# A change to a kernel

A Trainium2 kernel in raw Bass. Each change is traced through the code before it is run; then its result is given, and at the end why.

## The inputs

The reference program's inputs, by name, type and shape:

~~~text
x: float32 [16, 128, 512]
ctx_2048: float32 [16, 128, 512]
itok_B_779_1933: int32 [16]
L0_ffn_gate_w: float32 [8, 512]
L0_ffn_w1: float32 [8, 1024, 512]
L0_ffn_w2: float32 [8, 512, 1024]
L0_ffn_w3: float32 [8, 1024, 512]
~~~

## The kernel

This version passes the check below. Parts that the changes do not touch are left out, as marked.

~~~python
from contextlib import ExitStack
import numpy as np
import concourse.bass as bass
from concourse import mybir
ALU = mybir.AluOpType
ACT = mybir.ActivationFunctionType
F32 = mybir.dt.float32
BF16 = mybir.dt.bfloat16
I32 = mybir.dt.int32
U32 = mybir.dt.uint32
AX_X = mybir.AxisListType.X
P = 128
LOOP_FIRST, LOOP_LAST = 2, 6
LEAD = 4
ENGINE_STEPS = {"prep": 10, "keys": 4, "z": 4, "route_a": 6, "route_b": 5}
class Batch:
    def __init__(self, pair, parity, low, high):
        self.pair, self.parity = pair, parity
        self.low, self.high = low, high
    @property
    def n(self):
        return self.pair * 2 + self.parity
    def plus(self, k):
        p = self.parity + k
        return Batch(self.pair + p // 2, p % 2, self.low + k, self.high + k)
    def within(self, first, last):
        inside = first <= self.low and self.high <= last
        assert inside or self.high < first or self.low > last
        return inside
class Steps:
    def __init__(self, wait, sem, index, each):
        self.wait, self.sem, self.index, self.each, self.done = wait, sem, index, each, 0
    def step(self, instruction):
        self.done += 1
        instruction.then_inc(self.sem, 1)
        self.wait(self.sem, self.index * self.each + self.done)
    def end(self):
        assert self.done == self.each, (self.done, self.each)
def build(nc, x, ctx_kv, lengths, wpack, gate_t, out):
    B, HD, L = x.shape
    LK = ctx_kv.shape[2]
    H = 8
    DH = HD // H
    E, _, WLEN = wpack.shape
    D = L
    I = WLEN // (3 * D // P)
    KD, KI = D // P, I // P
    assert WLEN == KD * I * 2 + KI * D and HD == P and L == LK == 512
    SCALE = 1.0 / (64 ** 0.5 * float(np.log(20)))
    EPS = 1e-5
    TOK = B * P
    REG = TOK + P
    T = (2 * TOK + E * (P - 1)) // P
    SURE = 2 * TOK // P
    CH = 1024
    NCH = WLEN // CH
    CH2 = 2 * CH
    NCH2 = WLEN // CH2
    KROWS, MROW = 6 * DH, 6 * DH
    pd = nc.dram_tensor("parts_dram", [B, 2, P, 6, L], BF16, kind="Internal").ap()
    zs = nc.dram_tensor("slots_dram", [E * REG, D], F32, kind="Internal").ap()
    ys = nc.dram_tensor("expert_out_dram", [T * P, D], F32, kind="Internal").ap()
    sums_dram = nc.dram_tensor("sums_dram", [B, H, L], F32, kind="Internal").ap()
    recips_dram = nc.dram_tensor("recips_dram", [B, H, L], F32, kind="Internal").ap()
    maxima_dram = nc.dram_tensor("maxima_dram", [B, 2, H * L], BF16, kind="Internal").ap()
    with ExitStack() as cx:
        def sb(name, shape, dt):
            return cx.enter_context(nc.sbuf_tensor(name, shape, dt))
        def pb(name, shape, dt=F32):
            return cx.enter_context(nc.psum_tensor(name, shape, dt))
        def sem(name):
            return cx.enter_context(nc.semaphore(name))
        xres = sb("xres", [P, B, L], F32)
        W = sb("W", [P, 2 * 2 * WLEN], BF16)
        stage = sb("stage", [P, 2, CH], F32)
        ident = sb("ident", [P, P], F32)
        numbers = sb("numbers", [P, E], F32)
        first_rows = sb("first_rows", [P, E], F32)
# ... lines 79 to 84 left out
        U = sb("U", [P, 11264], F32)
        qs = U[:, 0:4096].bitcast(BF16).rearrange("p (b h q) -> p b h q", b=2, h=H)
        parts = U[:, 4096:7168].bitcast(BF16).rearrange("p (b c q) -> p b c q", b=2, c=6)
        vt = U[:, 7168:9216].rearrange("p (b k h c) -> p b k h c", b=2, k=4, h=H)
        cin = U[:, 9216:10240].rearrange("p (b k) -> p b k", b=2)
# ... lines 90 to 93 left out
        us = sb("us", [P, L], F32)
# ... lines 95 to 98 left out
        selu = sb("selu", [P, 2, P], F32)
        selb = sb("selb", [8, P], F32)
# ... lines 101 to 103 left out
        nm = sb("nm", [P, 2, P], F32)
# ... lines 105 to 122 left out
        mask_sum = sb("mask_sum", [P, E], BF16)
        ltri = sb("ltri", [P, P], BF16)
        onesb = sb("onesb", [P, P], BF16)
        idx = sb("idx", [P, 2, 2], I32)
        tio_i = sb("tio_i", [P, T + 1], I32)
        tio = sb("tio", [P, 2, T + 1], F32)
        upto = sb("upto", [P, E, E], F32)
        tab = sb("tab", [P, 4, T + 1], I32)
        etab = sb("etab", [P, 2, E], I32)
# ... lines 132 to 137 left out
        k3 = U[:, 7936:7936 + E * B].rearrange("p (e k) -> p e k", k=B)
        tiles, cum, tbase, base, delta, zero_rows, total = (small[:, n * E:(n + 1) * E] for n in range(7))
        expt, row_t = small[:, 128:128 + T], small[:, 192:192 + T]
        at_base = small[:, 256:256 + 2 * B]
        xrow = U[:, 0:1024].rearrange("p (b d) -> p b d", b=2)
        xT = U[:, 1024:2048].bitcast(BF16).rearrange("p (b s k t) -> p b s k t", b=2, s=2, k=KD)
        act_g = U[:, 2048:3072]
        hbuf = U[:, 3072:4096]
        hT = U[:, 4096:6144].bitcast(BF16).rearrange("p (b s k t) -> p b s k t", b=2, s=2, k=KI)
        yb = U[:, 6144:7168].rearrange("p (b d) -> p b d", b=2)
        stage2 = U[:, 7168:11264].rearrange("p (b c) -> p b c", b=2)
        gb = U[:, 7168:11264].rearrange("p (b a d) -> p b a d", b=4, a=2)
        sc = [pb(f"scores{i}", [P, 512]) for i in range(2)]
        p1 = [pb(f"rows{i}", [P, 1024]) for i in range(2)]
        ob = pb("heads_out", [P, 512])
        misc = pb("misc", [P, 512])
        up = [[p1[0][:, 0:512], p1[1][:, 0:512]], [p1[0][:, 512:1024], p1[1][:, 512:1024]]]
        hTp = [sc[0], sc[1]]
        names = """setup numbered consts rows_set gate_in len_in ln_ready sb_ready chain table_chain prep_steps keys_steps z_steps
            route_a_steps route_b_steps queries_out keys_out sums_out rec_out m_out den_in rec_in m_in cv_in p1_ready p1_used scores_ready
            exp_done pv_done og_ready vt_ps vt_ready u_ready us_ready r_ready t_ready x1_ready x1_kept zt_ps zt_ready
            gate_ready gate_used mask_ready rank_ready rank_used idx_ready rec_ready st1_steps
            st2_steps st1_ready st2_ready prep_done z_ready mt_ready m_steps m_ready chunk_steps chunk2_steps w_ready
            tab_ready zero_out tiles_done xt_ps xt_hi xt_lo up_ready silu_done h_ready ht_ps ht_hi ht_lo
            yb_ready pool_held dve_held sp_held gexp_ready gate_w_ready comb_steps comb_done out_done attn_done routed cnt_ready zero_ready tables_done cv_zero table_prep""".split()
        S = {n: sem(n) for n in names}
        loads = [sem(f"loads{i}") for i in range(2)]
        st_in = [[sem(f"stack{i}{j}") for j in range(2)] for i in range(2)]
        slots_out = [sem(f"slots_out{i}") for i in range(2)]
        w_in = [sem(f"w_in{i}") for i in range(2)]
        w2_in = [sem(f"w2_in{i}") for i in range(2)]
        xrow_in = [sem(f"xrow_in{i}") for i in range(2)]
        y_out = [sem(f"y_out{i}") for i in range(2)]
        g_in = [sem(f"g_in{i}") for i in range(4)]
        def slots(engine, body):
            for b in range(-3, 2 * LOOP_FIRST):
                body(Batch(b // 2, b % 2, b, b))
            with engine.Fori(LOOP_FIRST, LOOP_LAST) as i:
                for par in range(2):
                    body(Batch(i, par, 2 * LOOP_FIRST + par, 2 * LOOP_LAST - 2 + par))
            for b in range(2 * LOOP_LAST, B + 2):
                body(Batch(b // 2, b % 2, b, b))
        N_CONST = 10
        block = cx.enter_context(nc.Block())
        @block.sync
        def _(sp):
            sp.dma_start(len_i[:, :], lengths.partition_broadcast(P)).then_inc(S["len_in"], 16)
            sp.dma_start(gw[:, :, :], gate_t.rearrange("(k p) e -> p k e", p=P)).then_inc(S["gate_in"], 16)
            def reload(b, half_h):
                heads = slice(4 * half_h, 4 * half_h + 4)
                for n, stacked in enumerate((qs, ks)):
                    sp.dma_start(stacked[0:KROWS, b.parity, heads, :],
                                 pd[bass.ds(b.n, 1), n, 4 * DH * half_h:4 * DH * (half_h + 1)].rearrange(
                                     "o (h d) c q -> (o d c) h q", h=4)).then_inc(st_in[b.parity][half_h], 16)
            def store_parts(b, n):
                dst = pd[bass.ds(b.n, 1), n].rearrange("o p c q -> (o p) c q")
                src = parts[:, b.parity]
                for first, count, part in ((0, 3, 0), (3, 2, 1), (5, 1, 2)):
                    values = src[:, 0:count, :] if n == 0 else \
                        src[:, 3 + part:4 + part, :].to_broadcast([P, count, L])
                    sp.dma_start(dst[:, first:first + count, :], values).then_inc(S[("queries_out", "keys_out")[n]], 16)
            def slot(b):
# ... lines 200 to 205 left out
                if lb.within(0, B - 1):
                    if b.within(-1, B):
                        sp.wait_ge(S["keys_steps"], (b.n + 2) * ENGINE_STEPS["keys"])
                    sp.dma_start(xres[:, bass.ds(lb.n, 1), :], x[bass.ds(lb.n, 1)].rearrange("o p q -> p o q")) \
                        .then_inc(loads[lb.parity], 16)
                    sp.dma_start(cin[:, lb.parity, :], ctx_kv[bass.ds(lb.n, 1)].rearrange("o p q -> p (o q)")) \
                        .then_inc(loads[lb.parity], 16)
                pv, pbt = b.plus(-1), b.plus(2)
                behind, ahead2 = pv.within(0, B - 1), pbt.within(0, B - 1)
                if ahead2:
                    sp.wait_ge(S["keys_steps"], (b.n + 3) * ENGINE_STEPS["keys"])
                    store_parts(pbt, 1)
                if behind:
# ... lines 219 to 225 left out
                if ahead2:
                    sp.wait_ge(S["prep_done"], b.n + 3)
                    sp.nop().then_inc(S["sp_held"], 1)
                    store_parts(pbt, 0)
                if behind:
# ... lines 231 to 233 left out
                if ahead2:
                    sp.wait_ge(S["keys_out"], b.n * 48 + 144)
                    sp.nop().then_inc(S["sp_held"], 1)
                    sp.wait_ge(S["queries_out"], b.n * 48 + 144)
                    sp.nop().then_inc(S["sp_held"], 1)
                    if b.within(0, B - 1):
                        sp.wait_ge(S["scores_ready"], b.n * 32 + 16)
                    reload(pbt, 0)
                if behind:
                    sp.wait_ge(S["rec_out"], b.n * 16)
                    sp.nop().then_inc(S["sp_held"], 1)
                    if b.within(2, B):
                        sp.wait_ge(S["r_ready"], b.n - 1)
# ... lines 247 to 271 left out
            def load_tile(t, par):
                r = sp.value_load(tab[0:1, 0, bass.ds(t, 1)], min_val=0, max_val=E * REG - P)
                sp.dma_start(xrow[:, par, :], zs[bass.ds(r, P), :]).then_inc(xrow_in[par], 16)
            def store_tile(t, par):
                sp.wait_ge(S["yb_ready"], t + 1)
                sp.dma_start(ys[bass.ds(t * P, P), :], yb[:, par, :]).then_inc(y_out[par], 16)
# ... lines 278 to 282 left out
                    load_tile(i * 2 + par + 2, par)
                    store_tile(i * 2 + par, par)
            sp.wait_ge(S["xt_ps"], T - 2)
            load_tile(T - 1, 0)
            store_tile(T - 3, 0)
            store_tile(T - 2, 1)
            store_tile(T - 1, 0)
            with sp.Fori(0, B) as b:
                sp.wait_ge(S["comb_done"], b + 1)
                sp.dma_start(out[bass.ds(b, 1)].rearrange("o p d -> p o d"), xres[:, bass.ds(b, 1), :]) \
                    .then_inc(S["out_done"], 16)
            sp.wait_ge(S["out_done"], 16 * B)
        @block.gpsimd
        def _(pool):
            g = nc.gpsimd
            def hold(semaphore, value):
                pool.wait_ge(semaphore, value)
                g.nop().then_inc(S["pool_held"], 1)
            k = S["setup"]
            g.memset(ident[:, :], 0.0).then_inc(k, 1)
            g.memset(selu[:, :, :], 0.0).then_inc(k, 1)
            g.memset(selb[:, :], 0.0).then_inc(k, 1)
            g.memset(ltri[:, :], 1.0).then_inc(k, 1)
            g.memset(vt, 0.0).then_inc(k, 1)
            hold(k, 5)
            c = S["consts"]
            g.affine_select(out=ident[:, :], in_=ident[:, :], compare_op=ALU.not_equal, fill=1.0, base=0,
                            pattern=[[-1, P]], channel_multiplier=1).then_inc(c, 1)
            for gr in range(2):
                v = selu[:, gr, :].rearrange("p (h d) -> p h d", h=H)
                g.affine_select(out=v, in_=v, compare_op=ALU.not_equal, fill=1.0, base=128 * gr,
                                pattern=[[-32, H], [-1, DH]], channel_multiplier=1).then_inc(c, 1)
            v = selb[:, :].rearrange("p (h d) -> p h d", h=H)
            g.affine_select(out=v, in_=v, compare_op=ALU.not_equal, fill=1.0, base=0,
                            pattern=[[-1, H], [0, DH]], channel_multiplier=1).then_inc(c, 1)
            g.affine_select(out=ltri[:, :], in_=ltri[:, :], compare_op=ALU.is_gt, fill=0.0, base=0,
                            pattern=[[1, P]], channel_multiplier=-1).then_inc(c, 1)
            g.memset(onesb[:, :], 1.0).then_inc(c, 1)
            g.memset(vt[:, :, :, :, DH:DH + 1], 1.0).then_inc(c, 1)
            g.memset(nm[:, :, :], 0.0).then_inc(c, 1)
            g.memset(mhalf[:, :], -0.5).then_inc(c, 1)
            g.memset(zero[:, :], 0.0).then_inc(c, 1)
            g.iota(tio_i[:, :], pattern=[[1, T + 1]], base=0, channel_multiplier=0).then_inc(S["numbered"], 1)
            hold(c, N_CONST)
            def high_low(steps, dst_hi, dst_lo, src, tmp=None, moving=False):
                if moving:
                    steps.step(g.tensor_tensor(dst_hi, src, zero[:, :].to_broadcast(src.shape), ALU.add))
                else:
                    steps.step(g.tensor_scalar(dst_hi, src, 1.0, 0.0, ALU.mult, ALU.add))
                steps.step(g.tensor_tensor(tmp if tmp is not None else dst_lo, src, dst_hi, ALU.subtract))
            def split_chunk(n, n_pair, par):
                steps = Steps(hold, S["chunk_steps"], n, 2)
                hold(w_in[par], n_pair * 16 + 16)
                col = n * CH
                high_low(steps, W[:, bass.ds(col, CH)], W[:, bass.ds(col + WLEN, CH)], stage[:, par, :], moving=True)
                steps.end()
            def slot(b):
                pbt = b.plus(2)
                if pbt.within(0, B - 1):
                    st = Steps(hold, S["prep_steps"], pbt.n, ENGINE_STEPS["prep"])
                    hold(S["st1_ready"], b.n + 3)
                    if pbt.within(0, 0):
                        hold(S["sb_ready"], 1)
                    if pbt.within(2, B - 1):
                        hold(S["queries_out"], b.n * 48 + 48)
                    mean, var = mv1[:, pbt.parity, 0:1], mv1[:, pbt.parity, 1:2]
                    st.step(g.tensor_scalar(psc[:, 0:1], var, EPS, 1.0, ALU.add, ALU.mult))
                    st.step(g.tensor_tensor(psc[:, 1:2], psc[:, 0:1], mhalf[:, :], ALU.pow))
                    st.step(g.tensor_tensor(psc[:, 2:3], psc[:, 1:2], sb_col[:, bass.ds(pbt.n, 1)], ALU.mult))
                    st.step(g.tensor_scalar(psc[:, 3:4], mean, -1.0, 0.0, ALU.mult, ALU.add))
                    st.step(g.tensor_tensor(norm[:, :], xres[:, bass.ds(pbt.n, 1), :].rearrange("p o q -> p (o q)"),
                                            psc[:, 3:4].to_broadcast([P, L]), ALU.add))
                    st.step(g.tensor_scalar(norm[:, :], norm[:, :], psc[:, 2:3], 0.0, ALU.mult, ALU.add))
                    pt = parts[:, pbt.parity]
                    high_low(st, pt[:, 0, :], None, norm[:, :], rest[:, :])
                    high_low(st, pt[:, 1, :], pt[:, 2, :], rest[:, :])
                    st.end()
                    g.nop().then_inc(S["prep_done"], 1)
                if b.within(1, 1):
                    for n in range(2):
                        pool.dma_start(stage[:, n, :], wpack[0, :, n * CH:(n + 1) * CH]).then_inc(w_in[n], 16)
                if b.within(2, 1 + NCH):
                    n = b.n - 2
                    split_chunk(n, b.pair - 1, b.parity)
                    if b.within(2, NCH - 1):
                        pool.dma_start(stage[:, b.parity, :], wpack[0, :, bass.ds((n + 2) * CH, CH)]) \
                            .then_inc(w_in[b.parity], 16)
                    if b.within(1 + NCH, 1 + NCH):
                        g.nop().then_inc(S["w_ready"], 1)
                pv2 = b.plus(-2)
                if pv2.within(0, B - 1):
                    hold(S["idx_ready"], b.n - 1)
                    for a in range(2):
                        pool.indirect_dma_start(
                            out=zs[:, :], out_offset=bass.IndirectOffsetOnAxis(ap=idx[:, b.parity, a:a + 1], axis=0),
                            in_=z[:, b.parity, :], in_offset=None).then_inc(slots_out[b.parity], 16)
                lb = b.plus(3)
                if lb.within(0, B - 1):
                    st = Steps(hold, S["keys_steps"], lb.n, ENGINE_STEPS["keys"])
                    hold(loads[lb.parity], lb.pair * 32 + 32)
                    if lb.within(2, B - 1):
                        hold(S["keys_out"], b.n * 48 + 96)
                    pt = parts[:, lb.parity]
                    high_low(st, pt[:, 3, :], None, cin[:, lb.parity, :], rest[:, :])
                    high_low(st, pt[:, 4, :], pt[:, 5, :], rest[:, :])
                    st.end()
                pv = b.plus(-1)
                if pv.within(0, B - 1):
                    hold(S["t_ready"], b.n)
                    if pv.within(1, B - 1):
                        hold(S["x1_kept"], b.n - 1)
                    xr = xres[:, bass.ds(pv.n, 1), :].rearrange("p o q -> p (o q)")
                    g.tensor_tensor(x1[:, :], xr, tb[:, :], ALU.add).then_inc(S["x1_ready"], 1)
                    hold(S["st2_ready"], b.n)
                    st = Steps(hold, S["z_steps"], pv.n, ENGINE_STEPS["z"])
                    if pv.within(2, B - 1):
                        hold(S["zt_ps"], b.n - 2)
                        hold(slots_out[pv.parity], pv.pair * 32)
                    st.step(g.tensor_scalar(zsc[:, 0:1], mv2[:, 1:2], EPS, 1.0, ALU.add, ALU.mult))
                    st.step(g.tensor_tensor(zsc[:, 1:2], zsc[:, 0:1], mhalf[:, :], ALU.pow))
                    st.step(g.tensor_scalar(zsc[:, 2:3], mv2[:, 0:1], -1.0, 0.0, ALU.mult, ALU.add))
                    st.step(g.tensor_scalar(z[:, pv.parity, :], x1[:, :], zsc[:, 2:3], zsc[:, 1:2], ALU.add, ALU.mult))
                    st.end()
                    g.nop().then_inc(S["z_ready"], 1)
            slots(pool, slot)
            def expert(e, e_par):
                def load(ch):
                    pool.dma_start(stage2[:, ch % 2, :], wpack[bass.ds(e, 1), :, ch * CH2:(ch + 1) * CH2].rearrange(
                        "o p c -> p (o c)")).then_inc(w2_in[ch % 2], 16)
                for ch in range(2):
                    load(ch)
                for ch in range(NCH2):
                    steps = Steps(hold, S["chunk2_steps"], (e - 1) * NCH2 + ch, 2)
                    hold(w2_in[ch % 2], (e - 1) * (8 * NCH2) + (16 * (ch // 2) + 16))
                    col = e_par * half + ch * CH2
                    high_low(steps, W[:, col:col + CH2], W[:, col + WLEN:col + WLEN + CH2], stage2[:, ch % 2, :])
                    steps.end()
                    if ch + 2 < NCH2:
                        load(ch + 2)
                g.nop().then_inc(S["w_ready"], 1)
            hold(S["attn_done"], 1)
            hold(S["tables_done"], 1)
            expert(1, 1)
            with pool.Fori(1, E // 2) as i:
                for par in range(2):
                    e = i * 2 + par
                    last = pool.value_load(etab[0:1, 1, bass.ds(e - 2, 1)], min_val=1, max_val=T + 1)
                    hold(S["tiles_done"], last)
                    expert(e, par)
            hold(y_out[0], 16 * ((T + 1) // 2))
            hold(y_out[1], 16 * (T // 2))
            def gather(b, r):
                for a in range(2):
                    pool.indirect_dma_start(
                        out=gb[:, r, a, :], out_offset=None, in_=ys[:, :],
                        in_offset=bass.IndirectOffsetOnAxis(ap=fidx[:, b, a:a + 1], axis=0)) \
                        .then_inc(g_in[r], 16)
            for b in range(B):
                if b >= 4:
                    hold(S["comb_done"], b - 3)
                gather(b, b % 4)
        @block.scalar
        def _(act):
            s = nc.scalar
            act.wait_ge(S["len_in"], 16)
            s.activation(len_f[:, :], len_i[:, :], ACT.Copy).then_inc(S["ln_ready"], 1)
            act.wait_ge(S["ln_ready"], 1)
            s.activation(sb_col[:, :], len_f[:, :], ACT.Ln).then_inc(S["ln_ready"], 1)
            def slot(b):
                nb, pv, pv2 = b.plus(1), b.plus(-1), b.plus(-2)
                full, behind = b.within(0, B - 1), pv.within(0, B - 1)
                def exps(w, us_):
                    if not full:
                        return
                    for u in us_:
                        j, kk = u // 2, u % 2
                        if u == 0 and (w >= 2 or b.within(1, B - 1)):
                            act.wait_ge(S["pv_done"], b.n * 4 + (w - 1))
                        act.wait_ge(S["scores_ready"], b.n * 32 + (8 * w + u + 1))
                        s.activation(probs[:, w % 2, j, kk, :], sc[u % 2][:, :], ACT.Exp) \
                            .then_inc(S["exp_done"], 1)
                def take_out(bb, gr):
                    act.wait_ge(S["pv_done"], bb.n * 4 + 2 * gr + 2)
                    if bb.within(1, B - 1):
                        act.wait_ge(S["u_ready"], bb.n)
                        act.wait_ge(S["sums_out"], bb.n * 32)
                    s.activation(og[:, gr, :], ob[:, :], ACT.Copy).then_inc(S["og_ready"], 1)
                exps(0, range(0, 3))
                if pv2.within(0, B - 1):
# ... lines 472 to 485 left out
                if pv.within(0, B - 1):
                    act.wait_ge(S["u_ready"], b.n)
                    if pv.within(1, B - 1):
                        act.wait_ge(S["t_ready"], b.n - 1)
                    s.activation(us[:, :], misc[:, :], ACT.Copy).then_inc(S["us_ready"], 1)
                exps(1, range(4, 8))
                exps(2, range(6))
# ... lines 493 to 506 left out
            for e in range(1, E, 2):
                r = act.value_load(etab[0:1, 0, e:e + 1], min_val=0, max_val=E * REG - P)
                act.dma_start(zs[bass.ds(r, P), :], cv[:, :]).then_inc(S["zero_out"], 16)
            s.activation(len_f[:, 0:1], zero[:, :], ACT.Silu).then_inc(S["table_prep"], 1)
            def x_high(t, par):
                act.wait_ge(S["xt_ps"], t + 1)
                s.activation(xT[:, par, 0], misc[:, :].rearrange("p (k t) -> p k t", k=KD), ACT.Copy) \
                    .then_inc(S["xt_hi"], 1)
            def tile(t, par, first=False, last=False):
                if not first:
                    act.wait_ge(S["h_ready"], t * 2)
                for n in range(2):
                    act.wait_ge(S["up_ready"], t * 2 + n + 1)
                    s.activation(act_g[:, n * 512:(n + 1) * 512], up[n][0], ACT.Silu).then_inc(S["silu_done"], 1)
                if not last:
                    x_high(t + 1, 1 - par)
                act.wait_ge(S["ht_ps"], t + 1)
                for n in range(2):
                    s.activation(hT[:, par, 0, 4 * n:4 * n + 4, :], hTp[n][:, :].rearrange("p (k t) -> p k t", k=4),
                                 ACT.Copy).then_inc(S["ht_hi"], 1)
            x_high(0, 0)
            tile(0, 0, first=True)
            with act.Fori(0, (T - 3) // 2) as i:
                tile(i * 2 + 1, 1)
                tile(i * 2 + 2, 0)
            tile(T - 2, 1)
            tile(T - 1, 0, last=True)
        @block.vector
        def _(dve):
            v = nc.vector
            dve.wait_ge(S["ln_ready"], 2)
            v.tensor_scalar(sb_col[:, :], sb_col[:, :], SCALE, None, ALU.mult).then_inc(S["sb_ready"], 1)
            dve.wait_ge(S["consts"], N_CONST)
            st = Steps(dve.wait_ge, S["table_chain"], 0, 5)
            dve.wait_ge(S["numbered"], 1)
            st.step(v.tensor_copy(tio[:, 0, :], tio_i[:, :]))
            st.step(v.tensor_copy(numbers[:, :], tio_i[:, 0:E]))
            st.step(v.tensor_scalar(first_rows[:, :], numbers[:, :], float(REG), None, ALU.mult))
            st.step(v.tensor_scalar(tio[:, 1, :], tio[:, 0, :], float(P), None, ALU.mult))
            st.step(v.tensor_tensor(upto[:, :, :], numbers[:, :].unsqueeze(2).to_broadcast([P, E, E]),
                                    numbers[:, :].unsqueeze(1).to_broadcast([P, E, E]), ALU.is_ge))
            st.end()
            def set_rows():
                v.memset(mask_sum[:, :], 0.0).then_inc(S["rows_set"], 1)
                v.memset(ks[96:128], 0.0).then_inc(S["rows_set"], 1)
                v.memset(qs[96:128], 0.0).then_inc(S["rows_set"], 1)
                dve.wait_ge(S["rows_set"], 3)
                v.memset(ks[96:98], 1.0).then_inc(S["rows_set"], 1)
                dve.wait_ge(S["rows_set"], 4)
            def slot(b):
                nb, pv, pv2, ahead2 = b.plus(1), b.plus(-1), b.plus(-2), b.plus(2)
                def maxima(ks_):
                    for i in ks_:
                        k = (i + LEAD) % 16
                        bb = nb if i + LEAD < 16 else ahead2
                        if not bb.within(0, B - 1):
                            continue
                        if k == 0 and bb.within(2, B - 1):
                            dve.wait_ge(S["mt_ready"], bb.n - 1)
                        dve.wait_ge(S["p1_ready"], bb.n * 16 + (k + 1))
                        v.tensor_reduce(nm[:, bb.parity, 2 * k:2 * k + 2],
                                        p1[k % 2][:, :].rearrange("p (c k) -> p c k", c=2), AX_X, ALU.max,
                                        negate=True).then_inc(S["p1_used"], 1)
                routes = pv2.within(0, B - 1)
                maxima(range(0, 2))
                if routes:
                    a_steps = Steps(dve.wait_ge, S["route_a_steps"], pv2.n, ENGINE_STEPS["route_a"])
                    dve.wait_ge(S["gate_ready"], b.n - 1)
                    two = experts2[:, bass.ds(pv2.n, 1), :].rearrange("p o a -> p (o a)")
                    v.nop().then_inc(S["dve_held"], 1)
                    a_steps.step(v.max(sorted8[:, :], misc[:, 0:E]))
                    v.nop().then_inc(S["dve_held"], 1)
                    a_steps.step(v.max_index(order8[:, :], sorted8[:, :], misc[:, 0:E]))
                    v.nop().then_inc(S["gate_used"], 1)
                maxima(range(2, 3))
                if routes:
# ... lines 583 to 588 left out
                    a_steps.end()
                    v.nop().then_inc(S["mask_ready"], 1)
                maxima(range(3, 7))
                if pv.within(0, B - 1):
# ... lines 593 to 597 left out
                if routes:
                    b_steps = Steps(dve.wait_ge, S["route_b_steps"], pv2.n, ENGINE_STEPS["route_b"])
                    dve.wait_ge(S["rank_ready"], b.n - 1)
                    b_steps.step(v.tensor_tensor(place[:, 2, :], misc[:, 0:E], first_rows[:, :], ALU.add))
                    v.nop().then_inc(S["rank_used"], 1)
                    b_steps.step(v.tensor_tensor(mask_sum[:, :], mask_sum[:, :], maskb[:, :], ALU.add))
                    b_steps.step(v.tensor_tensor(place[:, 0:2, :], masks[:, :, :],
                                                 place[:, 2, :].unsqueeze(1).to_broadcast([P, 2, E]), ALU.mult))
                maxima(range(8, 9))
                if routes:
                    row = rows[:, bass.ds(pv2.n, 1), :].rearrange("p o a -> p (o a)")
                    b_steps.step(v.tensor_reduce(row, place[:, 0:2, :], AX_X, ALU.add))
                    if b.within(4, B + 1):
                        dve.wait_ge(slots_out[pv2.parity], pv2.pair * 32)
                    v.nop().then_inc(S["dve_held"], 1)
                    b_steps.step(v.tensor_copy(idx[:, b.parity, :], row))
                    b_steps.end()
                    v.nop().then_inc(S["idx_ready"], 1)
                maxima(range(9, 10))
                lb = b.plus(3)
                if lb.within(0, B - 1):
                    dve.wait_ge(loads[lb.parity], lb.pair * 32 + 32)
                    if lb.within(2, B - 1):
                        dve.wait_ge(S["prep_done"], b.n + 2)
                    if lb.within(1, B - 1):
                        dve.wait_ge(S["st1_ready"], b.n + 3)
                    v.bn_stats(st1[:, :], xres[:, bass.ds(lb.n, 1), :].rearrange("p o q -> p (o q)")) \
                        .then_inc(S["st1_steps"], 1)
                    dve.wait_ge(S["st1_steps"], b.n + 4)
                    v.nop().then_inc(S["dve_held"], 1)
                    v.bn_aggr(mv1[:, lb.parity, :], st1[:, :]).then_inc(S["st1_ready"], 1)
                if b.within(-2, -2):
                    set_rows()
                maxima(range(10, 12))
                if nb.within(0, B - 1):
                    dve.wait_ge(S["mt_ready"], b.n + 2)
                    if nb.within(1, B - 1):
                        dve.wait_ge(S["m_out"], b.n * 16 + 16)
                    v.tensor_copy(mrow[:, 0, :], misc[0:32, 0:P]).then_inc(S["m_steps"], 1)
                    dve.wait_ge(S["m_steps"], b.n + 2)
                    v.tensor_tensor(mrow[:, 1, :], misc[0:32, 0:P], mrow[:, 0, :], ALU.subtract) \
                        .then_inc(S["m_ready"], 1)
                maxima(range(12, 13))
                if pv.within(0, B - 1):
                    dve.wait_ge(S["r_ready"], b.n)
                    dve.wait_ge(S["us_ready"], b.n)
                    if pv.within(1, B - 1):
                        dve.wait_ge(S["x1_ready"], b.n - 1)
                    v.tensor_tensor(tb[:, :], misc[:, :], us[:, :], ALU.mult).then_inc(S["t_ready"], 1)
                maxima(range(13, 15))
                if pv.within(0, B - 1):
# ... lines 649 to 654 left out
                    if pv.within(1, B - 1):
                        dve.wait_ge(S["z_ready"], b.n - 1)
                    v.nop().then_inc(S["dve_held"], 1)
                    v.bn_aggr(mv2[:, :], st2[:, :]).then_inc(S["st2_ready"], 1)
                maxima(range(15, 16))
                if b.within(B, B):
                    v.memset(cv[:, :], 0.0).then_inc(S["cv_zero"], 1)
            slots(dve, slot)
            st = Steps(dve.wait_ge, S["table_chain"], 1, 5)
            link = st.step
            dve.wait_ge(S["pv_done"], 4 * B)
            link(v.tensor_tensor(gexp[:, :].unsqueeze(2), scores2[:, :, 1:2], scores2[:, :, 0:1], ALU.subtract))
            v.nop().then_inc(S["routed"], 1)
            link(v.tensor_tensor(c3, numbers[:, :].unsqueeze(1).to_broadcast([P, 2 * B, E]),
                                 experts2[:, :, :].rearrange("p b a -> p (b a)").unsqueeze(2).to_broadcast([P, 2 * B, E]), ALU.is_equal))
# ... lines 670 to 672 left out
            link(v.tensor_copy(etab[:, 0, :], zero_rows))
            v.nop().then_inc(S["zero_ready"], 1)
            link(v.tensor_tensor(k3, cnt.unsqueeze(2).to_broadcast([P, E, B]),
                                 tio[:, 1, 0:B].unsqueeze(1).to_broadcast([P, E, B]), ALU.is_gt))
# ... lines 677 to 691 left out
            link(v.tensor_scalar(tab[:, 3, :], tio[:, 0, :], cum[:, E - 1:E], None, ALU.is_le))
            v.nop().then_inc(S["tab_ready"], 1)
            link(v.tensor_tensor(tbase, cum, tiles, ALU.subtract))
            link(v.scalar_tensor_tensor(base, tbase, -float(P), first_rows[:, :], ALU.mult, ALU.add))
            link(v.tensor_tensor(c3, c3, base.unsqueeze(1).to_broadcast([P, 2 * B, E]), ALU.mult))
            link(v.tensor_reduce(at_base, c3, AX_X, ALU.add))
            link(v.tensor_tensor(fidx[:, :, :], rows[:, :, :], at_base.rearrange("p (b a) -> p b a", a=2), ALU.subtract))
            v.nop().then_inc(S["tables_done"], 1)
            dve.wait_ge(S["gexp_ready"], 1)
            link(v.tensor_scalar(gate[:, 1, :], gexp[:, :], 1.0, None, ALU.add))
            link(v.reciprocal(gate[:, 0, :], gate[:, 1, :]))
            link(v.tensor_tensor(gate[:, 1, :], gexp[:, :], gate[:, 0, :], ALU.mult))
            def x_low(t, par):
                dve.wait_ge(S["xt_hi"], t + 1)
                v.tensor_tensor(xT[:, par, 1], misc[:, :].rearrange("p (k t) -> p k t", k=KD), xT[:, par, 0],
                                ALU.subtract).then_inc(S["xt_lo"], 1)
            def take_y(t, par, early=False):
                dve.wait_ge(S["tiles_done"], t + 2)
                if not early:
                    dve.wait_ge(y_out[par], (t - par) * 8)
                v.tensor_copy(yb[:, par, :], ob[:, :]).then_inc(S["yb_ready"], 1)
            def tile(t, par, first=False, last=False, early=False):
                if not first:
                    dve.wait_ge(S["ht_ps"], t)
                for n in range(2):
                    dve.wait_ge(S["silu_done"], t * 2 + n + 1)
                    v.tensor_tensor(hbuf[:, n * 512:(n + 1) * 512], up[n][1], act_g[:, n * 512:(n + 1) * 512],
                                    ALU.mult).then_inc(S["h_ready"], 1)
                if not last:
                    x_low(t + 1, 1 - par)
                if not first:
                    take_y(t - 1, 1 - par, early)
                for n in range(2):
                    dve.wait_ge(S["ht_hi"], t * 2 + n + 1)
                    v.tensor_tensor(hT[:, par, 1, 4 * n:4 * n + 4, :], hTp[n][:, :].rearrange("p (k t) -> p k t", k=4),
                                    hT[:, par, 0, 4 * n:4 * n + 4, :], ALU.subtract).then_inc(S["ht_lo"], 1)
            x_low(0, 0)
            tile(0, 0, first=True)
# ... lines 730 to 736 left out
            take_y(T - 1, 0)
            v.nop().then_inc(S["comb_steps"], 1)
            with dve.Fori(0, B // 4) as i:
                for r in range(4):
# ... lines 741 to 749 left out
        def _(pe):
            m = nc.tensor
            pe.wait_ge(S["consts"], N_CONST)
            pe.wait_ge(S["rows_set"], 4)
            pe.wait_ge(S["gate_in"], 16)
            def slot(b):
                nb, pv, pv2 = b.plus(1), b.plus(-1), b.plus(-2)
# ... lines 757 to 773 left out
                def score(w, u):
                    j, kk = u // 2, u % 2
                    h, kc = 4 * (w // 2) + j, 2 * (w % 2) + kk
                    if w == 0 and u == 0:
                        pe.wait_ge(S["m_in"], b.n * 16 + 16)
                    if w or u >= 2 or b.within(1, B - 1):
                        pe.wait_ge(S["exp_done"], b.n * 32 + (8 * w + u - 1))
                    m.matmul(sc[u % 2][:, :], ks[:, b.parity, h, kc * P:(kc + 1) * P], qs[:, b.parity, h, :],
                             start=True, stop=True).then_inc(S["scores_ready"], 1)
# ... lines 783 to 797 left out
                for w in range(4):
                    for u in range(8):
# ... lines 800 to 847 left out
                        if (w, u) == (3, 0) and ahead:
                            pe.wait_ge(S["p1_used"], b.n * 16 + 32)
                            if reader:
                                pe.wait_ge(*reader)
                            m.transpose(misc[:, 0:P], nm[:, nb.parity, :], ident[:, :]).then_inc(S["mt_ready"], 1)
                            reader = (S["m_ready"], b.n + 2)
                        if (w, u) == (3, 1) and behind:
                            pe.wait_ge(S["rec_in"], b.n * 16)
                            if reader:
                                pe.wait_ge(*reader)
                            m.matmul(misc[:, :], selb[:, :], r8[:, :], start=True, stop=True).then_inc(S["r_ready"], 1)
                            reader = (S["t_ready"], b.n)
            slots(pe, slot)
            pe.wait_ge(S["og_ready"], 2 * B)
            m.nop().then_inc(S["attn_done"], 1)
            pe.wait_ge(S["rank_used"], B)
            pe.wait_ge(S["route_b_steps"], ENGINE_STEPS["route_b"] * B)
            m.matmul(misc[:, 0:E], onesb[:, :], mask_sum[:, :], start=True, stop=True).then_inc(S["cnt_ready"], 1)
            pe.wait_ge(S["tab_ready"], 1)
            m.nop().then_inc(S["tiles_done"], 1)
            def x_tile(t, par, first=False):
                pe.wait_ge(xrow_in[par], (t - par) * 8 + 16)
                if not first:
                    pe.wait_ge(S["xt_lo"], t)
                for k in range(KD):
                    ins = m.transpose(misc[:, k * P:(k + 1) * P], xrow[:, par, k * P:(k + 1) * P], ident[:, :])
                ins.then_inc(S["xt_ps"], 1)
            def split_products(bank, stat, w_off, n_chunks, stride, col):
                for k in range(n_chunks):
                    for n, (s_part, w_part) in enumerate(((0, 0), (0, 1), (1, 0))):
                        at_w = w_off + (w_part * WLEN + col + k * stride)
                        ins = m.matmul(bank, stat[:, s_part, k, :], W[:, bass.ds(at_w, 512)],
                                       start=(k == 0 and n == 0), stop=(k == n_chunks - 1 and n == 2))
                return ins
            def half_of(t):
                e = pe.value_load(tab[0:1, 1, bass.ds(t, 1)], min_val=0, max_val=1)
                return e * half
            def up_tile(t, par, first=False):
                ready = pe.value_load(tab[0:1, 2, bass.ds(t, 1)], min_val=1, max_val=E)
                off = half_of(t)
                pe.wait_ge(S["w_ready"], ready)
                pe.wait_ge(S["xt_lo"], t + 1)
                for n in range(2):
                    if not first:
                        pe.wait_ge(S["h_ready"], t * 2 - 1 + n)
                    for wn in range(2):
                        ins = split_products(up[n][wn], xT[:, par], off, KD, I, wn * KD * I + n * 512)
                    ins.then_inc(S["up_ready"], 1)
            def down_tile(t, par, first=False):
                off = half_of(t)
                pe.wait_ge(S["ht_lo"], t * 2 + 2)
                if not first:
                    pe.wait_ge(S["yb_ready"], t)
                ins = split_products(ob[:, :], hT[:, par], off, KI, D, 2 * KD * I)
                ins.then_inc(S["tiles_done"], 1)
            def h_tile(t, par, first=False):
                pe.wait_ge(S["h_ready"], t * 2 + 2)
                if not first:
                    pe.wait_ge(S["ht_lo"], t * 2)
                for k in range(KI):
                    ins = m.transpose(hTp[k // 4][:, (k % 4) * P:(k % 4 + 1) * P], hbuf[:, k * P:(k + 1) * P], ident[:, :])
                ins.then_inc(S["ht_ps"], 1)
            def tile(t, par, last=False, second=False):
                up_tile(t, par)
                if not last:
                    x_tile(t + 1, 1 - par)
                down_tile(t - 1, 1 - par, first=second)
                h_tile(t, par)
            def maybe_tile(t, par, last=False):
# ... lines 917 to 919 left out
                with pe.Else():
                    pe.wait_ge(S["xt_lo"], t + 1)
                    pe.wait_ge(S["h_ready"], t * 2)
                    for n in range(2):
                        m.nop().then_inc(S["up_ready"], 1)
                    if not last:
                        pe.wait_ge(xrow_in[1 - par], (t + 1 - (1 - par)) * 8 + 16)
                        m.nop().then_inc(S["xt_ps"], 1)
                    pe.wait_ge(S["ht_lo"], t * 2)
                    pe.wait_ge(S["yb_ready"], t - 1)
                    m.nop().then_inc(S["tiles_done"], 1)
                    pe.wait_ge(S["h_ready"], t * 2 + 2)
                    m.nop().then_inc(S["ht_ps"], 1)
            x_tile(0, 0, first=True)
            up_tile(0, 0, first=True)
# ... lines 935 to 949 left out
            with pe.Else():
                pe.wait_ge(S["ht_lo"], 2 * T)
                pe.wait_ge(S["yb_ready"], T - 1)
                m.nop().then_inc(S["tiles_done"], 1)
def kernel(x, ctx_2048, itok_B_779_1933, L0_ffn_gate_w, L0_ffn_w1, L0_ffn_w2, L0_ffn_w3):
    import concourse.bacc as _bacc
    from concourse.bass_utils import run_bass_kernel_spmd as _run
    def chunked(w):
        w = np.asarray(w)
        e, o, i = w.shape
        return w.transpose(0, 2, 1).reshape(e, i // P, P, o).transpose(0, 2, 1, 3).reshape(e, P, i // P * o)
# ... lines 961 to 969 left out
    args = [nc.dram_tensor(n, a.shape, mybir.dt.from_np(a.dtype), kind="ExternalInput").ap() for n, a in arrays.items()]
    out = nc.dram_tensor("out_dram", arrays["x_dram"].shape, F32, kind="ExternalOutput").ap()
# ... lines 972 to 975 left out
~~~

## The check

Each version is built for the chip and then run in the instruction-level simulator with its race detector on. The run must end, and the outputs must be finite and agree with the reference within bounds. A version can fail by a data race, a semaphore race, a deadlock, NaN or inf, wrong values, a read of memory that it has not written, or a refusal by the build. The simulator fills memory that was never written with NaN and refuses most reads of bytes that still belong to an earlier tile. The race detector takes semaphore waits and drains, with what follows from them, as order. Queue order serves between TensorE's matmuls and transposes, except in the row-tile case below; on another engine it does not order a compute instruction's write after an earlier compute instruction's read, whatever the distance. It also counts as data races, when nothing orders them, two engines on one PSUM bank and 32-partition quadrant, reads included; two matmuls from different row tiles of one tiling mode into one bank and quadrant; and two Pool instructions in which different Q7 cores both read or both write the same 16 partitions, the cores being counted from each operand's start partition. A wait on an engine's compute instruction covers its earlier compute instructions. Most reads of SBUF or PSUM bytes last written under another tensor's name are refused, padding included.

## Change 1, to the kernel above

~~~diff
--- before.py
+++ after.py
@@ -298,32 +298,34 @@
             def hold(semaphore, value):
                 pool.wait_ge(semaphore, value)
                 g.nop().then_inc(S["pool_held"], 1)
-            k = S["setup"]
-            g.memset(ident[:, :], 0.0).then_inc(k, 1)
-            g.memset(selu[:, :, :], 0.0).then_inc(k, 1)
-            g.memset(selb[:, :], 0.0).then_inc(k, 1)
-            g.memset(ltri[:, :], 1.0).then_inc(k, 1)
-            g.memset(vt, 0.0).then_inc(k, 1)
-            hold(k, 5)
             c = S["consts"]
-            g.affine_select(out=ident[:, :], in_=ident[:, :], compare_op=ALU.not_equal, fill=1.0, base=0,
-                            pattern=[[-1, P]], channel_multiplier=1).then_inc(c, 1)
-            for gr in range(2):
-                v = selu[:, gr, :].rearrange("p (h d) -> p h d", h=H)
-                g.affine_select(out=v, in_=v, compare_op=ALU.not_equal, fill=1.0, base=128 * gr,
-                                pattern=[[-32, H], [-1, DH]], channel_multiplier=1).then_inc(c, 1)
-            v = selb[:, :].rearrange("p (h d) -> p h d", h=H)
-            g.affine_select(out=v, in_=v, compare_op=ALU.not_equal, fill=1.0, base=0,
-                            pattern=[[-1, H], [0, DH]], channel_multiplier=1).then_inc(c, 1)
-            g.affine_select(out=ltri[:, :], in_=ltri[:, :], compare_op=ALU.is_gt, fill=0.0, base=0,
-                            pattern=[[1, P]], channel_multiplier=-1).then_inc(c, 1)
-            g.memset(onesb[:, :], 1.0).then_inc(c, 1)
-            g.memset(vt[:, :, :, :, DH:DH + 1], 1.0).then_inc(c, 1)
-            g.memset(nm[:, :, :], 0.0).then_inc(c, 1)
             g.memset(mhalf[:, :], -0.5).then_inc(c, 1)
             g.memset(zero[:, :], 0.0).then_inc(c, 1)
-            g.iota(tio_i[:, :], pattern=[[1, T + 1]], base=0, channel_multiplier=0).then_inc(S["numbered"], 1)
-            hold(c, N_CONST)
+            hold(c, 2)
+            def constants():
+                k = S["setup"]
+                g.memset(ident[:, :], 0.0).then_inc(k, 1)
+                g.memset(selu[:, :, :], 0.0).then_inc(k, 1)
+                g.memset(selb[:, :], 0.0).then_inc(k, 1)
+                g.memset(ltri[:, :], 1.0).then_inc(k, 1)
+                g.memset(vt, 0.0).then_inc(k, 1)
+                hold(k, 5)
+                g.affine_select(out=ident[:, :], in_=ident[:, :], compare_op=ALU.not_equal, fill=1.0, base=0,
+                                pattern=[[-1, P]], channel_multiplier=1).then_inc(c, 1)
+                for gr in range(2):
+                    v = selu[:, gr, :].rearrange("p (h d) -> p h d", h=H)
+                    g.affine_select(out=v, in_=v, compare_op=ALU.not_equal, fill=1.0, base=128 * gr,
+                                    pattern=[[-32, H], [-1, DH]], channel_multiplier=1).then_inc(c, 1)
+                v = selb[:, :].rearrange("p (h d) -> p h d", h=H)
+                g.affine_select(out=v, in_=v, compare_op=ALU.not_equal, fill=1.0, base=0,
+                                pattern=[[-1, H], [0, DH]], channel_multiplier=1).then_inc(c, 1)
+                g.affine_select(out=ltri[:, :], in_=ltri[:, :], compare_op=ALU.is_gt, fill=0.0, base=0,
+                                pattern=[[1, P]], channel_multiplier=-1).then_inc(c, 1)
+                g.memset(onesb[:, :], 1.0).then_inc(c, 1)
+                g.memset(vt[:, :, :, :, DH:DH + 1], 1.0).then_inc(c, 1)
+                g.memset(nm[:, :, :], 0.0).then_inc(c, 1)
+                g.iota(tio_i[:, :], pattern=[[1, T + 1]], base=0, channel_multiplier=0).then_inc(S["numbered"], 1)
+                hold(c, N_CONST)
             def high_low(steps, dst_hi, dst_lo, src, tmp=None, moving=False):
                 if moving:
                     steps.step(g.tensor_tensor(dst_hi, src, zero[:, :].to_broadcast(src.shape), ALU.add))
@@ -358,6 +360,8 @@
                     high_low(st, pt[:, 1, :], pt[:, 2, :], rest[:, :])
                     st.end()
                     g.nop().then_inc(S["prep_done"], 1)
+                    if b.within(-2, -2):
+                        constants()
                 if b.within(1, 1):
                     for n in range(2):
                         pool.dma_start(stage[:, n, :], wpack[0, :, n * CH:(n + 1) * CH]).then_inc(w_in[n], 16)
@@ -377,7 +381,7 @@
                             out=zs[:, :], out_offset=bass.IndirectOffsetOnAxis(ap=idx[:, b.parity, a:a + 1], axis=0),
                             in_=z[:, b.parity, :], in_offset=None).then_inc(slots_out[b.parity], 16)
                 lb = b.plus(3)
-                if lb.within(0, B - 1):
+                if lb.within(1, B - 1):
                     st = Steps(hold, S["keys_steps"], lb.n, ENGINE_STEPS["keys"])
                     hold(loads[lb.parity], lb.pair * 32 + 32)
                     if lb.within(2, B - 1):
@@ -422,6 +426,7 @@
                 g.nop().then_inc(S["w_ready"], 1)
             hold(S["attn_done"], 1)
             hold(S["tables_done"], 1)
+            hold(xrow_in[0], 16)
             expert(1, 1)
             with pool.Fori(1, E // 2) as i:
                 for par in range(2):
@@ -536,16 +541,17 @@
             v = nc.vector
             dve.wait_ge(S["ln_ready"], 2)
             v.tensor_scalar(sb_col[:, :], sb_col[:, :], SCALE, None, ALU.mult).then_inc(S["sb_ready"], 1)
-            dve.wait_ge(S["consts"], N_CONST)
-            st = Steps(dve.wait_ge, S["table_chain"], 0, 5)
-            dve.wait_ge(S["numbered"], 1)
-            st.step(v.tensor_copy(tio[:, 0, :], tio_i[:, :]))
-            st.step(v.tensor_copy(numbers[:, :], tio_i[:, 0:E]))
-            st.step(v.tensor_scalar(first_rows[:, :], numbers[:, :], float(REG), None, ALU.mult))
-            st.step(v.tensor_scalar(tio[:, 1, :], tio[:, 0, :], float(P), None, ALU.mult))
-            st.step(v.tensor_tensor(upto[:, :, :], numbers[:, :].unsqueeze(2).to_broadcast([P, E, E]),
-                                    numbers[:, :].unsqueeze(1).to_broadcast([P, E, E]), ALU.is_ge))
-            st.end()
+            def number():
+                dve.wait_ge(S["consts"], N_CONST)
+                st = Steps(dve.wait_ge, S["table_chain"], 0, 5)
+                dve.wait_ge(S["numbered"], 1)
+                st.step(v.tensor_copy(tio[:, 0, :], tio_i[:, :]))
+                st.step(v.tensor_copy(numbers[:, :], tio_i[:, 0:E]))
+                st.step(v.tensor_scalar(first_rows[:, :], numbers[:, :], float(REG), None, ALU.mult))
+                st.step(v.tensor_scalar(tio[:, 1, :], tio[:, 0, :], float(P), None, ALU.mult))
+                st.step(v.tensor_tensor(upto[:, :, :], numbers[:, :].unsqueeze(2).to_broadcast([P, E, E]),
+                                        numbers[:, :].unsqueeze(1).to_broadcast([P, E, E]), ALU.is_ge))
+                st.end()
             def set_rows():
                 v.memset(mask_sum[:, :], 0.0).then_inc(S["rows_set"], 1)
                 v.memset(ks[96:128], 0.0).then_inc(S["rows_set"], 1)
@@ -626,7 +632,16 @@
                     dve.wait_ge(S["st1_steps"], b.n + 4)
                     v.nop().then_inc(S["dve_held"], 1)
                     v.bn_aggr(mv1[:, lb.parity, :], st1[:, :]).then_inc(S["st1_ready"], 1)
+                if b.within(-3, -3):
+                    k_steps = Steps(dve.wait_ge, S["keys_steps"], 0, ENGINE_STEPS["keys"])
+                    pt = parts[:, 0]
+                    k_steps.step(v.tensor_copy(pt[:, 3, :], cin[:, 0, :]))
+                    k_steps.step(v.tensor_tensor(us[:, :], cin[:, 0, :], pt[:, 3, :], ALU.subtract))
+                    k_steps.step(v.tensor_copy(pt[:, 4, :], us[:, :]))
+                    k_steps.step(v.tensor_tensor(pt[:, 5, :], us[:, :], pt[:, 4, :], ALU.subtract))
+                    k_steps.end()
                 if b.within(-2, -2):
+                    number()
                     set_rows()
                 maxima(range(10, 12))
                 if nb.within(0, B - 1):
~~~

### Trace

1. The hunks, in order.
- Pool prologue: `mhalf` and `zero` memsets go first with `hold(c, 2)`. The other memsets, the selects and the iota move into `constants()`; they touch ident, selu, selb, ltri, vt, onesb, nm, tio_i and semaphores setup, consts, numbered.
- Pool slot: `constants()` is called at b=-2, after prep(0).
- Pool keys: `lb.within(0, B - 1)` becomes `lb.within(1, B - 1)`, so Pool skips batch 0. It touches parts slots 3..5, rest, keys_steps.
- Pool before `expert(1, 1)`: new `hold(xrow_in[0], 16)`.
- DVE prologue: the wait on consts and the table steps move into `number()`.
- DVE slot: at b=-3 four new steps form batch 0's keys in parts[:, 0, 3:6], with `us` as scratch and keys_steps as semaphore. At b=-2 `number()` precedes `set_rows()`.

2. Early constants. Prep(0) reads `mhalf` in its ALU.pow step; `hold(c, 2)` follows both memsets, the only increments of consts so far. `high_low` in prep is called without `moving`, so `zero` is not read there. ident, selu and the rest are not named in prep. The consts total is 2 early, then 1 (ident) + 2 (selu) + 1 (selb) + 1 (ltri) + 1 (onesb) + 1 (vt column) + 1 (nm) = 8, so 10 = N_CONST. The count agrees.

3. Who reads the late constants? PE opens with `pe.wait_ge(S["consts"], N_CONST)` and `rows_set` 4. DVE passes `number()` at b=-2 before its first maxima: at b=-3, `ahead2` is -1 and `nb` is -2, so all are skipped; at b=-2, `ahead2` is 0 only for i >= 12, and those calls come after `number()`. So nm is zeroed before its first reduce. tio_i is read after `numbered` 1. mask_sum, ks and qs rows are still set in `set_rows()`, before PE starts. This closes.

4. Does moving the consts wait close a cycle? DVE b=-3 needs loads[0] 32. Pool prep(0) at b=-2 needs `st1_ready` 1, from the bn_aggr at DVE b=-3, and `sb_ready` 1. `constants()` then runs on Pool alone. DVE b=-2 needs loads[1] 32 and st1_ready 1, then consts 10. Nothing printed on Pool before `constants()` waits for DVE b=-2. No cycle.

5. The new DVE steps' inputs. cin[:, 0] is loaded by the second DMA on loads[0]; DVE has waited for loads[0] >= 0*32+32 = 32 in the `lb` branch of the same slot, and 32 needs both DMAs in full. `k_steps.step(v.tensor_copy(pt[:, 3, :], cin[:, 0, :]))` writes bf16 in SBUF, and the subtraction takes two SBUF inputs at partition 0: legal. Each later step reads after its own wait. parts[:, 0, 0:3] is Pool's, and 3..5 are other bytes.

6. `us` as scratch. Its other printed writer is ACT, `s.activation(us[:, :], misc[:, :], ACT.Copy)`, at pv=0, so b=1, after u_ready 1. That descends from PE products over reloaded keys, which SP reloads after keys_out and so after the parts store. No overlap in the printed lines.

7. keys_steps now has two incrementing engines. Does anything order Pool's first increment after DVE's four?
DVE, b=-3: `Steps(dve.wait_ge, S["keys_steps"], 0, 4)` increments and waits for 1, 2, 3, 4.
Pool, b=-2: `Steps(hold, S["keys_steps"], lb.n, ...)` with lb.n=1. Its constructor performs no wait. The first `st.step` issues the tensor_scalar with `then_inc(keys_steps, 1)` and only afterwards holds for 1*4+1 = 5. A wait for 4 before that increment does not exist.

8. The waits Pool passes before that instruction, one by one:
- c >= 2: Pool's own.
- `hold(S["st1_ready"], b.n + 3)`, value 1: raised by `v.bn_aggr(mv1...)` at DVE b=-3. The k_steps block stands after it in DVE's program, so this covers earlier DVE work only.
- sb_ready 1: raised in DVE's prologue.
- prep_steps 1..10, setup 5, consts 10: Pool's own.
- `hold(loads[lb.parity], lb.pair * 32 + 32)`: loads[1] >= 32. In SP's slot b=-2 these loads stand before `sp.wait_ge(S["keys_steps"], (b.n + 3) * 4)` = 4, and the guard `if b.within(-1, B)` puts no keys wait before them at b=-2.
- `lb.within(2, B - 1)` is false, so there is no keys_out wait.
SP lines 200 to 205 are left out. The printed lines place none of the DVE steps before the loads.

9. The collision in numbers. DVE has finished two steps: keys_steps = 2. Pool's batch 1 tensor_scalar completes: 3. DVE issues its third step, the copy of `us` into pt[:, 4, :], and its wait for 3 is already met, so the subtraction for pt[:, 5, :] can start while the copy is unfinished. Likewise SP's wait for 4, which guards `store_parts(pbt, 1)` for batch 0, is met by three DVE increments and one from Pool. In the likely timing Pool is late, because ten prep steps and the constants come first, but that is no semaphore edge; the detector takes waits and drains as order, not elapsed time. Each of DVE's waits 1..4 can be met by different increments.

10. Was this safe before? Pool made batch 0's increments itself and waited for 4 before going on to batch 1, so one chain ordered all increments. The change removes Pool's hold at keys_steps 4 together with the block, and nothing replaces it. The later batches are again ordered on Pool alone: its hold at 5 needs all four DVE increments plus its own.

11. Remaining place: `hold(xrow_in[0], 16)`. It is raised by SP's load of tile 0, which reads tab. PE's `x_tile(0)` waits for the same 16 and needs no expert 1 weights. The second load on parity 0 comes after PE has taken tile 0, so a wait for 16 is met by the first load. vt and stage2 share U[:, 7168:9216], and `attn_done` still precedes `expert(1, 1)`. No deadlock from the printed lines.

12. Weighing. Data order, operands, constants and the deadlock question close on printed lines. What stays open is keys_steps: DVE's waits for 1 to 4 and Pool's first increment for batch 1 have no path between them. It is present on every schedule as a missing edge, early in the run, and the values would probably come out right. The forecast is a semaphore race on keys_steps, with some doubt left for the unseen SP lines.

Verdict before the run: it fails with a semaphore race (chance of passing: 9 in 100).

### Result

The version failed with a semaphore race.

~~~text
SemaphoreRace: Pool (I-890) increments semaphore 111:keys_steps from 4 to 5 and is not ordered after DVE (I-3632)'s wait for it >= 1, which can be met by DVE (I-3630) (incremented it to 1) and also by this update: on hardware the wait may pass after either.
~~~

## Trying a fix

Steps 7 to 10 found it: Pool's I-890, raising `keys_steps` from 4 to 5, opens batch 1, and DVE's I-3632 waits for I-3630's first increment. Pool must itself wait for 4 before its first step; only this branch lost that order.

~~~diff
--- before.py
+++ after.py
@@ -384,4 +384,6 @@
                 if lb.within(1, B - 1):
                     st = Steps(hold, S["keys_steps"], lb.n, ENGINE_STEPS["keys"])
+                    if lb.within(1, 1):
+                        hold(S["keys_steps"], ENGINE_STEPS["keys"])
                     hold(loads[lb.parity], lb.pair * 32 + 32)
                     if lb.within(2, B - 1):
~~~

Before Pool's first increment only DVE raises `keys_steps`, so a hold at 4 needs all four increments that DVE's waits and SP's wait for 4 count. Pool's increment to 5 then follows them. The counts stay the same. DVE's four steps at b=-3 need only loads already waited for, so no cycle appears. The remaining risk is a second fault in left-out lines, likely around `us` or the late constants, hidden by the early stop. Chance of passing: 88 in 100.

The patched version passed the check.

The run confirms that a hold at 4 before Pool's batch 1 ends the race, and no second fault showed; the patched version was not run on a chip. This cures the fault. Pool's batch 1 keys can no longer overlap DVE's batch 0 keys; the rest of the change stays. "Pool must itself wait for 4" is too strict: a wait on anything raised after the four increments would do. The forecast's risk in left-out lines was a guess. No hunk was tested alone.

## Why change 1 failed

For a wait for at least a count, where every increment is 1 as here, an increment that the wait did not count must be ordered after the wait or after the increments that it counted. The race message applies this rule. In the kernel before the change Pool made all these increments, and its hold at 4 came before batch 1.

A chip has no such order either. An early Pool increment could release a DVE step, or SP's store of batch 0's keys, before its producer completes; the Trainium skill's VectorE page reports stale same-engine reads without a semaphore. Ten prep steps and the constants make that timing unlikely; not run.

The trace in hindsight. The forecast was right, and by the true cause. Steps 7 and 8 decided it, and both hold: the constructor of `Steps` does not wait, and none of Pool's listed holds covers the `k_steps` block. Step 8 rested partly on the left-out SP lines 200 to 205; the message settles that nothing there gives the order. Step 6 leaned on unseen writers of `us`, and step 11 on unseen tile loads for `xrow_in[0]`; the patched version keeps both places and passes the check.

To carry over. When a block of a counted chain moves to another engine but keeps its semaphore, check, for every wait on that semaphore, that each increment which the wait does not count is ordered after the wait or after the increments that it counts. A hold at the moved block's full count before the next increment is one way to do this.
